# A change to a kernel

A Trainium2 kernel in Tile for eight cores. Each change is traced through the code before it is run; then its result is given, and at the end why.

## The reference

~~~python
import numpy as np
import jax
import jax.numpy as jnp
def _softmax(x, axis=-1):
    return jax.nn.softmax(x, axis=axis)
def _gelu(x):
    return jax.nn.gelu(x, approximate=True)
def _silu(x):
    return jax.nn.silu(x)
def _sigmoid(x):
    return jax.nn.sigmoid(x)
def _layernorm(x, axis=-1, eps=1e-05):
    m = jnp.mean(x, axis=axis, keepdims=True)
    v = jnp.var(x, axis=axis, keepdims=True)
    return (x - m) / jnp.sqrt(v + eps)
def _scatter_add(tgt, idx, src, axis=0):
    return tgt.at[idx].add(src)
def _segment_sum(src, seg, n):
    return jax.ops.segment_sum(src, seg, n)
kernel_name = 'mk_prb_d1_jaxref_r4_9d6eb3'
def setup_float32(seed: int=0):
    np.random.seed(seed)
    _w = jnp.asarray
    def _L0_attn_setup():
        import jax, jax.numpy as jnp
        import numpy as np
        N_HEAD = 16
        MA_K = 0.02
        LEAKY_SLOPE = 0.02
        NEG_INF = -1000000000.0
        def _heads(t, H):
            B, T, C = t.shape
            return t.reshape(B, T, H, C // H).transpose(0, 2, 1, 3)
        key = jax.random.key(0)
        k1, k2, k3, k4 = jax.random.split(key, 4)
        B, T, C = (2, 512, 256)
        x = jax.random.normal(k1, (B, T, C), dtype=jnp.float32)
        s = 1.0 / np.sqrt(C)
        W_attn = jax.random.normal(k2, (C, 2 * C), dtype=jnp.float32) * s
        W_k2 = jax.random.normal(k3, (C, C), dtype=jnp.float32) * s
        W_proj = jax.random.normal(k4, (C, C), dtype=jnp.float32) * s
        return {'x': x, 'W_attn': W_attn, 'W_k2': W_k2, 'W_proj': W_proj}
    _L0_attn_in = _L0_attn_setup()
    def _L0_ffn_setup():
        import jax, jax.numpy as jnp
        import numpy as np
        DIM = 256
        def _reference_tuple_inner(x, W_r, W_k, W_v, mu_r, mu_k):
            B, T, C = x.shape
            x_prev = jnp.concatenate([jnp.zeros((B, 1, C), x.dtype), x[:, :-1, :]], axis=1)
            xr = mu_r * x + (1.0 - mu_r) * x_prev
            xk = mu_k * x + (1.0 - mu_k) * x_prev
            r = jax.nn.sigmoid(jnp.einsum('btc,dc->btd', xr, W_r))
            k = jnp.einsum('btc,dc->btd', xk, W_k)
            k_act = jnp.square(jax.nn.relu(k))
            out = r * jnp.einsum('btc,dc->btd', k_act, W_v)
            new_state = x[:, -1, :]
            return (out, new_state)
        key = jax.random.key(0)
        ks = jax.random.split(key, 6)
        B, T, C = (8, 512, DIM)
        x = jax.random.normal(ks[0], (B, T, C), dtype=jnp.float32)
        s = 1.0 / np.sqrt(C)
        W_r = jax.random.uniform(ks[1], (C, C), jnp.float32, -s, s)
        W_k = jax.random.uniform(ks[2], (C, C), jnp.float32, -s, s)
        W_v = jax.random.uniform(ks[3], (C, C), jnp.float32, -s, s)
        mu_r = jax.random.uniform(ks[4], (C,), jnp.float32)
        mu_k = jax.random.uniform(ks[5], (C,), jnp.float32)
        return {'x': x, 'W_r': W_r, 'W_k': W_k, 'W_v': W_v, 'mu_r': mu_r, 'mu_k': mu_k}
    _L0_ffn_in = _L0_ffn_setup()
    _d = {'L0_attn_x': _L0_attn_in['x'], 'L0_attn_W_attn': _L0_attn_in['W_attn'], 'L0_attn_W_k2': _L0_attn_in['W_k2'], 'L0_attn_W_proj': _L0_attn_in['W_proj'], 'L0_ffn_W_r': _L0_ffn_in['W_r'], 'L0_ffn_W_k': _L0_ffn_in['W_k'], 'L0_ffn_W_v': _L0_ffn_in['W_v'], 'L0_ffn_mu_r': _L0_ffn_in['mu_r'], 'L0_ffn_mu_k': _L0_ffn_in['mu_k']}
    _x0 = _d['L0_attn_x']
    _d['L0_attn_x'] = jax.random.normal(jax.random.fold_in(jax.random.key(0), 1), (4, 2048, 256), dtype=_x0.dtype)
    del _x0
    return _d
def reference_float32(L0_attn_x, L0_attn_W_attn, L0_attn_W_k2, L0_attn_W_proj, L0_ffn_W_r, L0_ffn_W_k, L0_ffn_W_v, L0_ffn_mu_r, L0_ffn_mu_k):
    def _L0_attn_ref(x, W_attn, W_k2, W_proj):
        import jax, jax.numpy as jnp
        import numpy as np
        N_HEAD = 16
        MA_K = 0.02
        LEAKY_SLOPE = 0.02
        NEG_INF = -1000000000.0
        def _heads(t, H):
            B, T, C = t.shape
            return t.reshape(B, T, H, C // H).transpose(0, 2, 1, 3)
        B, T, C = x.shape
        H = N_HEAD
        d = C // H
        scale = 1.0 / jnp.sqrt(jnp.asarray(d, x.dtype))
        qk = x @ W_attn
        q, k = jnp.split(qk, 2, axis=-1)
        q = _heads(q, H)
        k = _heads(k, H)
        v = _heads(x, H)
        scores = jnp.einsum('bhtd,bhsd->bhts', q, k) * scale
        causal = jnp.tril(jnp.ones((T, T), dtype=bool))
        scores = jnp.where(causal, scores, NEG_INF)
        attn = jax.nn.softmax(scores, axis=-1)
        y = jnp.einsum('bhts,bhsd->bhtd', attn, v)
        e = v[:, :, 1:, :] - y[:, :, :-1, :]
        k2 = _heads(x[:, :-1, :] @ W_k2, H)
        q2 = q[:, :, 1:, :]
        qa = -jax.nn.leaky_relu(-q2 * scale, negative_slope=LEAKY_SLOPE)
        ka = jax.nn.sigmoid(MA_K * (k2 * scale))
        w = jnp.einsum('bhtd,bhsd->bhts', qa, ka)
        w = jnp.tril(w)
        y2 = jnp.einsum('bhts,bhsd->bhtd', w, e)
        y2 = jnp.concatenate([jnp.zeros_like(y2[:, :, :1, :]), y2], axis=2)
        def merge(t):
            return t.transpose(0, 2, 1, 3).reshape(B, T, C)
        return merge(y) @ W_proj + merge(y2) @ W_proj
    def _L0_ffn_ref(x, W_r, W_k, W_v, mu_r, mu_k):
        import jax, jax.numpy as jnp
        import numpy as np
        DIM = 256
        def _reference_tuple_inner(x, W_r, W_k, W_v, mu_r, mu_k):
            B, T, C = x.shape
            x_prev = jnp.concatenate([jnp.zeros((B, 1, C), x.dtype), x[:, :-1, :]], axis=1)
            xr = mu_r * x + (1.0 - mu_r) * x_prev
            xk = mu_k * x + (1.0 - mu_k) * x_prev
            r = jax.nn.sigmoid(jnp.einsum('btc,dc->btd', xr, W_r))
            k = jnp.einsum('btc,dc->btd', xk, W_k)
            k_act = jnp.square(jax.nn.relu(k))
            out = r * jnp.einsum('btc,dc->btd', k_act, W_v)
            new_state = x[:, -1, :]
            return (out, new_state)
        return _reference_tuple_inner(x, W_r, W_k, W_v, mu_r, mu_k)[0]
    x = L0_attn_x
    xn = _layernorm(x, axis=-1)
    x = x + _L0_attn_ref(xn, L0_attn_W_attn, L0_attn_W_k2, L0_attn_W_proj) + _L0_ffn_ref(xn, L0_ffn_W_r, L0_ffn_W_k, L0_ffn_W_v, L0_ffn_mu_r, L0_ffn_mu_k)
    return x
_drawn_inputs = setup_float32
def setup_float32(seed=0):
    import zlib
    import numpy as np
    out = dict(_drawn_inputs(seed))
    spreads = {}
    factors = {'L0_attn_W_k2': 64.0,
     'L0_ffn_W_r': 8.0,
     'L0_ffn_W_k': 8.0,
     'L0_ffn_W_v': 8.0,
     'L0_ffn_mu_r': 8.0,
     'L0_ffn_mu_k': 8.0,
     'L0_attn_W_attn': 8.0,
     'L0_attn_W_proj': 6.532}
    for name, (base, spread) in spreads.items():
        noise = np.random.default_rng([zlib.crc32(name.encode()), seed]).standard_normal(out[name].shape)
        drawn = base * np.exp(spread * noise) if base else spread * noise
        out[name] = jnp.asarray(drawn.astype(out[name].dtype))
    for name, factor in factors.items():
        out[name] = (out[name] * factor).astype(out[name].dtype)
    return out
def setup_inputs():
    return {k: jnp.asarray(v).astype(jnp.bfloat16) for k, v in setup_float32(0).items()}
def reference(**inputs):
    out = reference_float32(**{k: v.astype(jnp.float32) for k, v in inputs.items()})
    return jax.tree.map(lambda v: v.astype(jnp.bfloat16), out)
~~~

## The kernel

This version passes the check below.

~~~python
import collections
import contextlib
import ml_dtypes
import numpy as np
from concourse import mybir
import concourse.bass as bass
from concourse.kernels.custom_comms.mesh import tile_mesh_allgather_device, tile_mesh_alltoall_device
AF = mybir.ActivationFunctionType
ALU = mybir.AluOpType
AX = mybir.AxisListType
BF = mybir.dt.bfloat16
F32 = mybir.dt.float32
RG = [list(range(8))]
NEG = -1.0e30
class Ring:
    def __init__(self, n=3):
        self.n, self.i, self.free, self.pend = n, 0, [0.0] * n, []
    def take(self):
        s = self.i % self.n
        self.i += 1
        self.pend.append(s)
        return s
    def at(self, d=0):
        return self.free[(self.i + d) % self.n]
    def done(self, t):
        for s in self.pend:
            self.free[s] = t
        self.pend = []
class Lane:
    def __init__(self):
        self.q = collections.deque()
        self.ready = 0.0
def input_shard_spec():
    return {}
def kernel(tc, ins, outs):
    nc = tc.nc
    x = ins["L0_attn_x"]
    Wa, Wk2, Wp = ins["L0_attn_W_attn"], ins["L0_attn_W_k2"], ins["L0_attn_W_proj"]
    Wr, Wk, Wv = ins["L0_ffn_W_r"], ins["L0_ffn_W_k"], ins["L0_ffn_W_v"]
    mur, muk = ins["L0_ffn_mu_r"], ins["L0_ffn_mu_k"]
    out = outs[0]
    pid = nc.partition_id()
    b = pid // 2
    hf = pid % 2
    edge = np.ones((8, 16), np.float32)
    edge[0, 0:4] = 0.0
    edge_t = nc.inline_tensor(edge)
    bf = ml_dtypes.bfloat16
    r = np.arange(128)
    ident_t = nc.inline_tensor(np.eye(128, dtype=np.float32).astype(bf))
    pos = 64 * np.arange(2)[None, :, None] + (r % 64)[:, None, None]
    mlo_n = np.where(r[None, None, :] > pos, NEG, 0.0)
    mhi_n = np.where(r[None, None, :] < pos, NEG, 0.0)
    i64_n = ((r % 64)[:, None] == np.arange(64)[None, :]).astype(np.float32)
    mask_t = nc.inline_tensor(np.concatenate([mlo_n.reshape(128, 256), mhi_n.reshape(128, 256), i64_n], axis=1).astype(np.float32).astype(bf))
    kb_n = (r % 32 == 16).astype(np.float32)[:, None]
    sm_n = np.broadcast_to((r // 32)[:, None, None, None] == np.arange(4)[None, None, :, None], (128, 2, 4, 16)).reshape(128, 128)
    cf_t = nc.inline_tensor(np.concatenate([kb_n, sm_n.astype(np.float32)], axis=1).astype(np.float32))
    es = contextlib.ExitStack()
    with es:
        cst = es.enter_context(tc.sbuf_pool(name="cst", bufs=1))
        wk = es.enter_context(tc.sbuf_pool(name="wk", bufs=2))
        ptp = es.enter_context(tc.sbuf_pool(name="ptp", bufs=5))
        ps_m = es.enter_context(tc.psum_pool(name="ps_m", bufs=2))
        ps_e = es.enter_context(tc.psum_pool(name="ps_e", bufs=3))
        ps_v = es.enter_context(tc.psum_pool(name="ps_v", bufs=1))
        ring = Ring()
        def misc(shape, dt=F32):
            ring.take()
            return ps_e.tile(shape, dt, name="pe")
        xall = cst.tile([128, 4, 4, 256], BF, name="xall")
        xa = [xall[:, k] for k in range(4)]
        xv = [cst.tile([128, 4, 128], BF, name=f"xv{k}") for k in range(4)]
        wq_s = cst.tile([128, 2, 128], BF, name="wq_s")
        wk_s = cst.tile([128, 2, 128], BF, name="wk_s")
        wk2_s = cst.tile([128, 2, 128], BF, name="wk2_s")
        wp = cst.tile([128, 2, 256], BF, name="wp")
        def ld_x(k, eng):
            src = x[bass.ds(b, 1), 512 * k:512 * (k + 1), :].rearrange("o (i p) c -> p (o i) c", p=128)
            eng.dma_start(out=xa[k], in_=src)
        ident = cst.tile([128, 128], BF, name="ident")
        msk = cst.tile([128, 576], BF, name="msk")
        cf = cst.tile([128, 129], F32, name="cf")
        ld_x(0, nc.sync)
        nc.sync.dma_start(out=ident[:], in_=ident_t[:, :])
        nc.sync.dma_start(out=cf[:], in_=cf_t[:, :])
        nc.scalar.dma_start(out=wk_s[:], in_=Wa[:, bass.ds(hf * 128 + 256, 128)].rearrange("(c p) n -> p c n", p=128))
        nc.scalar.dma_start(out=wq_s[:], in_=Wa[:, bass.ds(hf * 128, 128)].rearrange("(c p) n -> p c n", p=128))
        nc.scalar.dma_start(out=msk[:], in_=mask_t[:, :])
        nc.scalar.dma_start(out=wk2_s[:], in_=Wk2[:, bass.ds(hf * 128, 128)].rearrange("(c p) n -> p c n", p=128))
        for k in range(4):
            if k:
                ld_x(k, nc.sync)
            src = x[bass.ds(b, 1), 512 * k:512 * (k + 1), bass.ds(hf * 128, 128)].rearrange("o (i p) c -> p (o i) c", p=128)
            nc.sync.dma_start(out=xv[k][:], in_=src)
        nc.sync.dma_start(out=wp[:], in_=Wp[:, :].rearrange("(c p) n -> p c n", p=128))
        wf_s = {}
        for nm, W in (("r", Wr), ("k", Wk), ("v", Wv)):
            t = cst.tile([128, 2, 256], BF, name=f"wf_s{nm}")
            nc.sync.dma_start(out=t[:], in_=W[:, :].rearrange("(c p) n -> p c n", p=128))
            wf_s[nm] = t
        mu_s = cst.tile([128, 2, 2], BF, name="mu_s")
        with nc.allow_non_contiguous_dma(reason="small"):
            nc.sync.dma_start(out=mu_s[:, 0, :], in_=mur[:].rearrange("(c p) -> p c", p=128))
            nc.sync.dma_start(out=mu_s[:, 1, :], in_=muk[:].rearrange("(c p) -> p c", p=128))
        xo = cst.tile([128, 4, 2, 256], BF, name="xo")
        for bb in range(4):
            src = x[bb, :, :].rearrange("(k t) d -> t k d", t=512)[bass.ds(pid * 64, 64), :, :]
            nc.sync.dma_start(out=xo[64 * (bb % 2):64 * (bb % 2) + 64, :, bb // 2, :], in_=src)
        xp = cst.tile([16, 256], BF, name="xp")
        nc.sync.dma_start(out=xp[0:4, :], in_=x[:, bass.ds((pid * 64 + 2047) % 2048, 1), :].rearrange("b o d -> (b o) d"))
        for k in range(1, 4):
            nc.sync.dma_start(out=xp[4 * k:4 * k + 4, :], in_=x[:, bass.ds(pid * 64 + (512 * k - 1), 1), :].rearrange("b o d -> (b o) d"))
        edge_s = cst.tile([16, 1], F32, name="edge_s")
        with nc.allow_non_contiguous_dma(reason="small"):
            nc.sync.dma_start(out=edge_s[:], in_=edge_t[bass.ds(pid, 1), :].rearrange("o p -> p o"))
        i64 = msk[:, 512:576]
        def mlo(x, q):
            return msk[64 * x:64 * x + 64, 128 * q:128 * q + 128]
        def mhi(x, q):
            return msk[64 * x:64 * x + 64, 256 + 128 * q:384 + 128 * q]
        kbias = cf[:, 0:1]
        smask = cf[:, 1:129]
        pads = {}
        for name in ("wkp", "wqp", "wk2p"):
            pads[name] = cst.tile([128, 2, 8, 32], BF, name=name)
            nc.vector.memset(pads[name][:], 0.0)
        wqp, wkp, wk2p = pads["wqp"], pads["wkp"], pads["wk2p"]
        def padw(dst, src):
            nc.vector.tensor_copy(dst[:, :, :, 0:16], src[:].rearrange("p c (h d) -> p c h d", d=16))
        mpad = cst.tile([128, 2, 4, 256], BF, name="mpad")
        nc.vector.memset(mpad[:], 0.0)
        phalf = cst.tile([128, 16], F32, name="phalf")
        nc.vector.memset(phalf[:], -0.5)
        vaug = [cst.tile([128, 4 * 8 * 17 + 32 - 17], BF, name=f"vaug{k}") for k in range(4)]
        for k in range(4):
            nc.gpsimd.memset(vaug[k][:, 16:544:17], 1.0)
            nc.gpsimd.memset(vaug[k][:, 544:], 0.0)
        vsh = cst.tile([128, 16, 128], BF, name="vsh")
        nc.gpsimd.memset(vsh[:, 15, :], 0.0)
        sbd = cst.tile([128, 4, 128], BF, name="sbd")
        qbd = [cst.tile([128, 4, 512], BF, name=f"qbd{G}") for G in range(2)]
        qbm = [cst.tile([128, 2, 512], BF, name=f"qbm{G}") for G in range(2)]
        for t in qbm:
            nc.vector.memset(t[:], 0.0)
        wqz = cst.tile([128, 2, 2, 8, 32], BF, name="wqz")
        ebt = [cst.tile([128, 128], BF, name=f"eb{i}") for i in range(2)]
        def late_memsets():
            for G in range(2):
                nc.gpsimd.memset(qbd[G][:], 0.0)
        def stats(src, n, parts, name):
            st = wk.tile([parts, n, 6], F32, name=name + "st")
            mv = cst.tile([parts, n, 2], F32, name=name + "mv")
            rs = cst.tile([parts, n], F32, name=name + "rs")
            def part(lo, hi):
                for i in range(lo, hi):
                    nc.vector.bn_stats(st[:, i, :], src[:, i, :])
                for i in range(lo, hi):
                    nc.vector.bn_aggr(mv[:, i, :], st[:, i, :])
            def fin():
                nc.vector.tensor_scalar(rs[:], mv[:, :, 1], 1e-5, None, op0=ALU.add)
                nc.gpsimd.tensor_tensor(rs[:], rs[:], phalf[0:parts, 0:n], op=ALU.pow)
            return mv, rs, part, fin
        xnT = [cst.tile([128, 2, 512], BF, name=f"xnT{k}") for k in range(4)]
        qT = [[cst.tile([128, 512], BF, name=f"qT{G}_{k}") for k in range(4)] for G in range(2)]
        qa = [[cst.tile([128, 512], BF, name=f"qa{G}_{k}") for k in range(4)] for G in range(2)]
        kT = [[cst.tile([128, 512], BF, name=f"kT{G}_{k}") for k in range(4)] for G in range(2)]
        kaT = [[cst.tile([128, 512], BF, name=f"kaT{G}_{k}") for k in range(4)] for G in range(2)]
        kat = [cst.tile([128, 4, 256], BF, name=f"kat{k}") for k in range(4)]
        vc = cst.tile([128, 16, 128], BF, name="vc")
        def prologue(k):
            mv, rs, part, fin = stats(xa[k], 4, 128, f"ln{k}")
            for i in (0, 2):
                part(i, i + 2)
                if k:
                    yield 0, 0, 850, 0
            fin()
            if k:
                yield 0, 0, 100, 1500
            if k == 0:
                padw(wkp, wk_s)
                padw(wqp, wq_s)
            xn = wk.tile([128, 4, 256], BF, name="xn")
            for i in range(4):
                nc.vector.tensor_scalar(xn[:, i, :], xa[k][:, i, :], mv[:, i, 0:1], rs[:, i:i + 1], op0=ALU.subtract, op1=ALU.mult)
                if k and i % 2 == 1:
                    yield 0, 0, 520, 0
            for i in range(4):
                nc.gpsimd.tensor_scalar(vc[:, 4 * k + i, :], xv[k][:, i, :], mv[:, i, 0:1], rs[:, i:i + 1], op0=ALU.subtract, op1=ALU.mult)
            nc.gpsimd.tensor_copy(vaug[k][:, 0:544].rearrange("p (i h d) -> p i h d", i=4, h=8)[:, :, :, 0:16], vc[:, 4 * k:4 * k + 4, :].rearrange("p i (h d) -> p i h d", d=16))
            yield
            for c in range(2):
                tp = misc([128, 512], BF)
                for i in range(4):
                    nc.tensor.transpose(tp[:, 128 * i:128 * i + 128], xn[:, i, 128 * c:128 * c + 128], ident[:])
                if k == 0 and c == 0:
                    nc.vector.tensor_copy(xnT[k][:, c, :], tp[:])
                else:
                    nc.scalar.copy(xnT[k][:, c, :], tp[:])
                yield
            def proj(w, G):
                pq = misc([128, 512], F32)
                for c in range(2):
                    nc.tensor.matmul(pq[:], w[:, c, 4 * G:4 * G + 4, :].rearrange("p h d -> p (h d)"), xnT[k][:, c, :], start=(c == 0), stop=(c == 1))
                return pq
            for G in range(2):
                pk = proj(wkp, G)
                nc.scalar.activation(kT[G][k][:], pk[:], AF.Identity, bias=kbias)
                yield
                pq = proj(wqp, G)
                if k == 0:
                    nc.vector.tensor_copy(qT[G][k][:], pq[:])
                else:
                    nc.scalar.copy(qT[G][k][:], pq[:])
                nc.scalar.activation(qa[G][k][:], pq[:], AF.Relu, scale=-0.245)
                ql = wk.tile([128, 512], BF, name="ql")
                nc.gpsimd.tensor_scalar(ql[:], qT[G][k][:], -0.005, 0.0, op0=ALU.mult, op1=ALU.add)
                nc.gpsimd.tensor_tensor(qa[G][k][:], qa[G][k][:], ql[:], op=ALU.add)
                yield
        def prologue2(k):
            for G in range(2):
                pk = misc([128, 512], F32)
                for c in range(2):
                    nc.tensor.matmul(pk[:], wk2p[:, c, 4 * G:4 * G + 4, :].rearrange("p h d -> p (h d)"), xnT[k][:, c, :], start=(c == 0), stop=(c == 1))
                nc.scalar.activation(kaT[G][k][:], pk[:], AF.Tanh, scale=0.0025)
                nc.gpsimd.tensor_scalar(kaT[G][k][:], kaT[G][k][:], 0.5, 0.5, op0=ALU.mult, op1=ALU.add)
                yield
            for i2 in range(2):
                pk = misc([128, 2, 256], F32)
                for ii in range(2):
                    i = 2 * i2 + ii
                    for c in range(2):
                        nc.tensor.matmul(pk[:, ii, :], xnT[k][:, c, 128 * i:128 * i + 128], wk2p[:, c, :, :].rearrange("p h d -> p (h d)"), start=(c == 0), stop=(c == 1))
                nc.scalar.activation(kat[k][:, 2 * i2:2 * i2 + 2, :], pk[:], AF.Tanh, scale=0.0025)
                nc.gpsimd.tensor_scalar(kat[k][:, 2 * i2:2 * i2 + 2, :], kat[k][:, 2 * i2:2 * i2 + 2, :], 0.5, 0.5, op0=ALU.mult, op1=ALU.add)
                yield
        ysb = [cst.tile([128, 4, 128], BF, name=f"ysb{k}") for k in range(4)]
        qbmd = set()
        def fill_qbm(k, G):
            if (k, G) in qbmd:
                return
            qbmd.add((k, G))
            eng = nc.vector if k == 0 else nc.gpsimd
            for g in range(4):
                eng.tensor_copy(qbm[G][32 * g:32 * g + 32, g % 2, :], qT[G][k][32 * g:32 * g + 32, :])
        def mdst(base):
            ap = bass.AP(tensor=base.tensor, offset=base.offset + 16, ap=[list(base.ap[0]), [64, 2], [160, 2]])
            return ap
        def max_items(a, n, G):
            items = []
            for i in range(a, a + n):
                k, ii = i // 4, i % 4
                L = 128 * (i + 1)
                nch = (L + 511) // 512
                mpt = wk.tile([128, 4, 4], F32, name="mpt", bufs=4)
                for c in range(nch):
                    w = min(512, L - 512 * c)
                    hs = [(0, 1, 2, 3)] if w <= 256 else [(0, 2), (1, 3)]
                    for gs in hs:
                        last = c == nch - 1
                        def pe(k=k, ii=ii, c=c, w=w, gs=gs, last=last):
                            pm = ps_m.tile([128, len(gs), 1024 // len(gs)], F32, name="pm")
                            half = len(gs) // 2
                            order = [(x * half + y, gs[x * half + y]) for y in range(half) for x in range(2)]
                            for n2, g in order:
                                rs = slice(64 * (g // 2), 64 * (g // 2) + 64)
                                nc.tensor.matmul(pm[:, n2, 0:w], qbm[G][rs, g % 2, 128 * ii:128 * ii + 128], kT[G][c][rs, 0:w], start=(n2 % half == 0), stop=True, skip_group_check=True)
                            if last:
                                for q in range(2):
                                    for n2, g in order:
                                        o = w - 128 + 64 * q
                                        nc.tensor.matmul(pm[:, n2, o:o + 64], mhi(g // 2, q), i64[64 * (g // 2):64 * (g // 2) + 64, :], start=False, stop=True, skip_group_check=True)
                            return pm
                        def dve(pm, i=i, c=c, w=w, gs=gs, mpt=mpt, nch=nch, last=last):
                            nc.vector.tensor_reduce(mpt[:, gs[0]:gs[-1] + 1:gs[1] - gs[0], c], pm[:, :, 0:w], axis=AX.X, op=ALU.max)
                            if last and gs[-1] == 3:
                                base = mpad[:, G, i % 4, :]
                                nc.vector.tensor_reduce(mdst(base), mpt[:, :, 0:nch].rearrange("p (x z) c -> p x z c", z=2), axis=AX.X, op=ALU.max, negate=True)
                        items.append((gs, pe, dve, 85 + 1.042 * w * len(gs), (len(gs) // 2) * (w + 128 * last)))
            return items
        def qaug(a, n, G):
            k, o = a // 4, 128 * (a % 4)
            qg = wk.tile([128, 2, 512], BF, name="qg", bufs=3)
            for z in range(2):
                pq = misc([128, 128 * n], F32)
                for c in range(2):
                    nc.tensor.matmul(pq[:], wqz[:, c, z, 4 * G:4 * G + 4, :].rearrange("p h d -> p (h d)"), xnT[k][:, c, o:o + 128 * n], start=(c == 0), stop=True, skip_group_check=c > 0)
                for ii in range(n):
                    nc.tensor.matmul(pq[:, 128 * ii:128 * ii + 128], mpad[:, G, (a + ii) % 4, 128 * z:128 * z + 128], ident[:], start=False, stop=True, skip_group_check=True)
                nc.scalar.copy(qg[:, z, 0:128 * n], pq[:])
            return qg
        pvb = ps_v.tile([128, 4, 4, 32], F32, name="pv")
        npv = [0]
        class ExpUnit:
            def __init__(self, a, n, G):
                self.a, self.n, self.G = a, n, G
                self.pv = None
                self.qg = None
                self.first = True
                segs = [(j, 0, n) for j in range(a)] + [(a + d, d, n - d) for d in range(n)]
                if n == 4:
                    segs[-2], segs[-1] = segs[-1], segs[-2]
                self.items = []
                cur, w = [], 0
                for (j, d, m) in segs:
                    if w + m > 4:
                        self.items.append(cur)
                        cur, w = [], 0
                    cur.append((j, d, m, w))
                    w += m
                self.items.append(cur)
                self.todo = [(st, gp) for st in range(len(self.items)) for gp in range(2)]
                self.left = len(self.todo)
                self.pts = {}
            def width(self, st):
                return 128 * sum(m for _, _, m, _ in self.items[st])
            def pick(self, gp):
                st = self.todo[0][0]
                for it in self.todo[0:2]:
                    if it[0] == st and it[1] != gp:
                        self.todo.remove(it)
                        return it
                return self.todo.pop(0)
            def kw(self, j, g):
                return kT[self.G][j // 4][64 * (g // 2):64 * (g // 2) + 64, 128 * (j % 4):128 * (j % 4) + 128]
            def pe(self, st, gp, inter):
                gs = (gp, gp + 2)
                out = []
                for g in gs:
                    ring.take()
                    out.append(ps_e.tile([128, 512], F32, name="pe"))
                mms = [(p, g, n, x) for p, g in zip(out, gs) for n, x in enumerate(self.items[st])]
                if inter:
                    mms.sort(key=lambda y: y[2])
                for p, g, n, (j, d, m, w) in mms:
                    q = self.qg[64 * (g // 2):64 * (g // 2) + 64, g % 2, :]
                    nc.tensor.matmul(p[:, 128 * w:128 * (w + m)], self.kw(j, g), q[:, 128 * d:128 * (d + m)], start=(n == 0), stop=True, skip_group_check=n > 0)
                for (j, d, m, w) in self.items[st]:
                    if j >= self.a:
                        for q in range(2):
                            for p, g in zip(out, gs):
                                o = 128 * w + 64 * q
                                nc.tensor.matmul(p[:, o:o + 64], mlo(g // 2, q), i64[64 * (g // 2):64 * (g // 2) + 64, :], start=False, stop=True, skip_group_check=True)
                return out
            def act(self, st, gp, ps):
                if st not in self.pts:
                    self.pts[st] = ptp.tile([128, 4, 512], BF, name="pt")
                w = self.width(st)
                for g2 in range(2):
                    nc.scalar.activation(self.pts[st][:, gp + 2 * g2, 0:w], ps[g2][:, 0:w], AF.Exp, scale=0.25)
            def pvmm(self, st, gp):
                a, n, G, pt = self.a, self.n, self.G, self.pts[st]
                if self.pv is None:
                    if n == 4 or npv[0] + n > 4:
                        npv[0] = 0
                    self.pv = pvb[:, npv[0]:npv[0] + n]
                    npv[0] += n
                for g in (gp, gp + 2):
                    for (j, d, m, w) in self.items[st]:
                        for ii in range(d, d + m):
                            o = 128 * (w + ii - d)
                            c = 17 * (8 * (j % 4) + 4 * G + g)
                            nc.tensor.matmul(self.pv[:, ii, g, :], pt[:, g, o:o + 128], vaug[j // 4][:, c:c + 32], start=self.first, stop=True, skip_group_check=True)
                            self.first = False
                self.left -= 1
                if self.left == 0:
                    k, o = a // 4, a % 4
                    rl = wk.tile([128, 4, 4, 1], F32, name="rl")
                    nc.vector.reciprocal(rl[:, 0:n], self.pv[:, :, :, 16:17])
                    nc.vector.tensor_tensor(ysb[k][:, o:o + n, 64 * G:64 * G + 64].rearrange("p i (g d) -> p i g d", d=16), self.pv[:, :, :, 0:16], rl[:, 0:n].to_broadcast([128, n, 4, 16]), op=ALU.mult)
                    return True
                return False
        sacc = [cst.tile([128, 128], F32, name=f"sacc{i}") for i in range(2)]
        zT = [cst.tile([128, 512], BF, name=f"zT{k}") for k in range(4)]
        ztok = [cst.tile([128, 4, 128], BF, name=f"ztok{z}") for z in range(2)]
        linw = {}
        def fill_qbd(k):
            for G in range(2):
                for g in range(4):
                    nc.gpsimd.tensor_copy(qbd[G][32 * g:32 * g + 32, g, :], qa[G][k][32 * g:32 * g + 32, :])
        def lin_w():
            while "v" not in done:
                yield 0, 0, 0, 1000
            for i in range(16):
                k, ii = i // 4, i % 4
                while ("p2", k) not in done or i > nz[0] + 2:
                    yield 0, 0, 0, 500
                if ii == 0:
                    fill_qbd(k)
                    yield 0, 0, 0, 4500
                wts = []
                for G in range(2):
                    pw = misc([128, 4, 128], F32)
                    nc.tensor.matmul(pw[:], kaT[G][k][:, 128 * ii:128 * ii + 128], qbd[G][:, :, 128 * ii:128 * ii + 128], start=True, stop=True)
                    wt = wk.tile([128, 4, 128], BF, name="wt", bufs=6)
                    nc.scalar.copy(wt[:], pw[:])
                    nc.gpsimd.affine_select(out=wt[:], in_=wt[:], compare_op=ALU.is_ge, fill=0.0, base=-1, pattern=[[0, 4], [1, 128]], channel_multiplier=-1)
                    wts.append(wt)
                    if G == 1:
                        linw[i] = wts
                    yield 260, 478, 0, 0
        nz = [0]
        def lin(i):
            k, ii = i // 4, i % 4
            while i not in linw:
                yield 0, 0, 0, 300
            eb = ebt[i % 2]
            nc.gpsimd.tensor_tensor(eb[:], ysb[k][:, ii, :], vsh[:, i, :], op=ALU.subtract)
            yield 0, 0, 0, 600
            if i < 15:
                pst = misc([128, 2, 64], F32)
                for G in range(2):
                    nc.tensor.matmul(pst[:, G, :], kat[k][:, ii, 128 * G:128 * G + 128], eb[:, 64 * G:64 * G + 64], start=(G == 0), stop=True, skip_group_check=True)
                sa = sacc[i % 2]
                if i == 0:
                    nc.scalar.copy(sa[:], pst[:].rearrange("p g d -> p (g d)"))
                else:
                    sd = wk.tile([128, 128], F32, name="sd")
                    nc.scalar.copy(sd[:], pst[:].rearrange("p g d -> p (g d)"))
                    nc.gpsimd.tensor_tensor(sa[:], sd[:], sacc[(i - 1) % 2][:], op=ALU.add)
                nc.gpsimd.tensor_tensor(sbd[:, i % 4, :], sa[:], smask, op=ALU.mult)
                yield 120, 160, 0, 0
            lin_z(i)
            nz[0] = i + 1
            yield 450, 160, 0, 500
            if i % 4 == 3:
                tp = misc([128, 512], BF)
                for i2 in range(4):
                    nc.tensor.transpose(tp[:, 128 * i2:128 * i2 + 128], ztok[k % 2][:, i2, :], ident[:])
                nc.scalar.copy(zT[k][:], tp[:])
                fin = Lane()
                fin.q.append(task(finish(k), ("fin", k)))
                lanes.insert(0, fin)
                yield 300, 478, 0, 0
        def lin_z(i):
            k, ii = i // 4, i % 4
            eb, wts = ebt[i % 2], linw[i]
            pz = misc([128, 128], F32)
            nc.tensor.matmul(pz[:], ident[:], ysb[k][:, ii, :], start=True, stop=True)
            if i > 0:
                for G in range(2):
                    nc.tensor.matmul(pz[:, 64 * G:64 * G + 64], qa[G][k][:, 128 * ii:128 * ii + 128], sbd[:, (i - 1) % 4, 64 * G:64 * G + 64], start=False, stop=True, skip_group_check=True)
            for h in range(8):
                nc.tensor.matmul(pz[:, 16 * h:16 * h + 16], wts[h // 4][:, h % 4, :], eb[:, 16 * h:16 * h + 16], start=False, stop=True, skip_group_check=True)
            nc.scalar.copy(ztok[k % 2][:, ii, :], pz[:])
        R = cst.tile([128, 8, 256], F32, name="R")
        def ffn():
            mu_f = cst.tile([128, 2, 2], F32, name="mu_f")
            mu1 = cst.tile([128, 2, 2], F32, name="mu1")
            nc.vector.tensor_copy(mu_f[:], mu_s[:])
            nc.vector.tensor_scalar(mu1[:], mu_f[:], -1.0, 1.0, op0=ALU.mult, op1=ALU.add)
            wT = {}
            for nm in ("r", "k", "v"):
                tp = misc([128, 2, 256], BF)
                for c in range(2):
                    for dd in range(2):
                        nc.tensor.transpose(tp[:, c, 128 * dd:128 * dd + 128], wf_s[nm][:, dd, 128 * c:128 * c + 128], ident[:])
                if nm == "v":
                    t = cst.tile([128, 2, 256], BF, name="wvT")
                    nc.scalar.mul(t[:], tp[:], 0.5)
                    wT["v"] = t
                else:
                    z = 0 if nm == "r" else 1
                    a = cst.tile([128, 2, 2, 256], BF, name=f"w{nm}T")
                    for c in range(2):
                        nc.scalar.activation(a[:, 0, c, :], tp[:, c, :], AF.Copy, scale=mu_f[:, z, c:c + 1])
                        nc.scalar.activation(a[:, 1, c, :], tp[:, c, :], AF.Copy, scale=mu1[:, z, c:c + 1])
                    wT[nm] = a
                yield
            xof = xo[:].rearrange("p k q d -> p (k q) d")
            mv, rs, part, fin = stats(xof, 8, 128, "lnf")
            mvp, rsp, partp, finp = stats(xp[:].unsqueeze(1), 1, 16, "lnp")
            partp(0, 1)
            finp()
            yield 0, 0, 500, 0
            for i in range(0, 8, 2):
                part(i, i + 2)
                yield 0, 0, 850, 0
            fin()
            nc.gpsimd.tensor_tensor(rsp[:], rsp[:], edge_s[:], op=ALU.mult)
            yield 0, 0, 100, 2000
            xof_n = cst.tile([128, 8, 256], BF, name="xof_n")
            for i in range(8):
                nc.vector.tensor_scalar(xof_n[:, i, :], xof[:, i, :], mv[:, i, 0:1], rs[:, i:i + 1], op0=ALU.subtract, op1=ALU.mult)
                if i % 2:
                    yield 0, 0, 520, 0
            xp_n = cst.tile([16, 256], BF, name="xp_n")
            nc.vector.tensor_scalar(xp_n[:], xp[:], mvp[:, 0, 0:1], rsp[:, 0:1], op0=ALU.subtract, op1=ALU.mult)
            xT = cst.tile([128, 2, 16, 64], BF, name="xT")
            xpT = cst.tile([128, 2, 16, 64], BF, name="xpT")
            for c in range(2):
                for q in range(2):
                    tp = misc([128, 8, 64], BF)
                    for i in range(4):
                        nc.tensor.transpose(tp[:, 2 * i:2 * i + 2, :].rearrange("p a b -> p (a b)"), xof_n[:, 4 * q + i, 128 * c:128 * c + 128], ident[:])
                    nc.scalar.copy(xT[:, c, 8 * q:8 * q + 8, :], tp[:])
                    yield
                tp = misc([128, 16], BF)
                nc.tensor.transpose(tp[:], xp_n[:, 128 * c:128 * c + 128], ident[0:16, 0:16])
                nc.vector.tensor_copy(xpT[:, c, :, 0], tp[:])
                nc.gpsimd.tensor_copy(xpT[:, c, :, 1:64], xT[:, c, :, 0:63])
            xs = [xT, xpT]
            kact = cst.tile([128, 2, 1024], BF, name="kact")
            for dd in range(2):
                for q in range(2):
                    pk = misc([128, 8, 64], F32)
                    n = 0
                    for s in range(2):
                        for c in range(2):
                            nc.tensor.matmul(pk[:], wT["k"][:, s, c, 128 * dd:128 * dd + 128], xs[s][:, c, 8 * q:8 * q + 8, :], start=(n == 0), stop=(n == 3))
                            n += 1
                    rk = wk.tile([128, 512], BF, name="rk")
                    nc.scalar.activation(rk[:], pk[:].rearrange("p a b -> p (a b)"), AF.Relu)
                    nc.gpsimd.tensor_tensor(kact[:, dd, 512 * q:512 * q + 512], rk[:], rk[:], op=ALU.mult)
                    yield
            for i2 in range(4):
                pr = misc([128, 2, 256], F32)
                for ii in range(2):
                    i = 2 * i2 + ii
                    n = 0
                    for s in range(2):
                        for c in range(2):
                            nc.tensor.matmul(pr[:, ii, :], xs[s][:, c, 2 * i:2 * i + 2, :].rearrange("p a b -> p (a b)"), wT["r"][:, s, c, :], start=(n == 0), stop=(n == 3))
                            n += 1
                th = wk.tile([128, 2, 256], F32, name="th", bufs=1)
                nc.scalar.activation(th[:], pr[:], AF.Tanh, scale=0.5)
                yield
                pf = misc([128, 2, 256], F32)
                for ii in range(2):
                    i = 2 * i2 + ii
                    for e in range(2):
                        nc.tensor.matmul(pf[:, ii, :], kact[:, e, 128 * i:128 * i + 128], wT["v"][:, e, :], start=(e == 0), stop=(e == 1))
                nc.vector.scalar_tensor_tensor(R[:, 2 * i2:2 * i2 + 2, :], th[:], 1.0, pf[:], op0=ALU.add, op1=ALU.mult)
                nc.gpsimd.tensor_tensor(R[:, 2 * i2:2 * i2 + 2, :], R[:, 2 * i2:2 * i2 + 2, :], xof[:, 2 * i2:2 * i2 + 2, :], op=ALU.add)
                yield
        zr = [cst.tile([128, 8, 64], BF, name=f"zr{k}") for k in range(4)]
        osb = [cst.tile([128, 2, 256], BF, name=f"osb{k}") for k in range(4)]
        every = [xall[:].rearrange("p k i c -> p (k i c)").rearrange("p (r f) -> p r f", r=8)] * 4
        def finish(k):
            yield 0, 0, 0, 300
            tile_mesh_alltoall_device(tc, zr[k][:], zT[k][:].rearrange("p (s t) -> p s t", s=8), replica_groups=RG)
            yield 0, 0, 0, 9000
            while "ffn" not in done:
                yield 0, 0, 0, 2000
            for q in range(2):
                po = misc([128, 256], F32)
                for b2 in range(2):
                    for h in range(2):
                        nc.tensor.matmul(po[64 * b2:64 * b2 + 64, :], zr[k][:, 4 * q + 2 * b2 + h, :], wp[:, h, :], start=(h == 0), stop=(h == 1))
                nc.vector.tensor_tensor(osb[k][:, q, :], po[:], R[:, 2 * k + q, :], op=ALU.add)
                yield 500, 0, 350, 0
            yield 0, 0, 0, 500
            tile_mesh_allgather_device(tc, every[k], osb[k][:].rearrange("p q d -> p (q d)"), "R p f -> S p R f", replica_groups=RG)
            yield 0, 0, 0, 9000
            for bb in range(4):
                q, b2 = bb // 2, bb % 2
                nc.sync.dma_start(
                    out=out[bb, 512 * k:512 * k + 512, :].rearrange("(r t) d -> t r d", t=64),
                    in_=every[k][64 * b2:64 * b2 + 64, :, 256 * q:256 * q + 256],
                )
        units = [(a, 4, G) for a in (0, 4, 8) for G in range(2)] + [(12, 4, 0), (12, 2, 1), (14, 2, 1)]
        done = set()
        pro, linl, ffnl, wl = Lane(), Lane(), Lane(), Lane()
        lanes = [pro, linl, wl, ffnl]
        def task(gen, tag):
            for c in gen:
                yield c
            done.add(tag)
        def with_wqz():
            nc.vector.memset(wqz[:], 0.0)
            for z in range(2):
                nc.vector.tensor_copy(wqz[:, :, z, z:8:2, 0:16], wq_s[:].rearrange("p c (h d) -> p c h d", d=16)[:, :, z:8:2, :])
        def vshift():
            nc.gpsimd.dma_start(out=vsh[0:127, :, :], in_=vc[1:128, :, :])
            nc.gpsimd.dma_start(out=vsh[127:128, 0:15, :], in_=vc[0:1, 1:16, :])
            padw(wk2p, wk2_s)
            late_memsets()
            yield 0, 0, 150, 0
        SEM = 190.0
        GHZ = 1.95
        class M:
            pe = act = dve = 0.0
            rg = [0.0] * 4
            row = False
            pm = [0.0, 0.0]
            pmi = 0
        m = M()
        def row_mm(g, cols, wait):
            t = max(m.pe, m.rg[g], wait)
            if not m.row:
                t = max(t, max(m.rg)) + 109
                m.row = True
            m.pe = t
            m.rg[g] = t + cols / GHZ
            return m.rg[g]
        def full_mm(dur, wait):
            t = max(m.pe, max(m.rg), wait) + (109 if m.row else 0)
            m.row = False
            m.pe = t + dur
            m.rg = [m.pe] * 4
            return m.pe
        def step(lane):
            while lane.q:
                w = ring.at()
                try:
                    c = next(lane.q[0])
                except StopIteration:
                    lane.q.popleft()
                    continue
                if c is None:
                    c = (430, 478, 0, 0)
                pe, act, dve, dly = c
                if pe:
                    e = full_mm(pe, w + SEM)
                else:
                    e = m.pe
                fin = e + SEM
                if act:
                    m.act = max(m.act, e + SEM) + act
                    fin = m.act
                if dve:
                    m.dve = max(m.dve, e + SEM) + dve
                    fin = max(fin, m.dve)
                ring.done(fin)
                lane.ready = fin + SEM + dly if pe or act or dve else max(lane.ready, e) + dly
                return True
            return False
        done.add(("p", 0))
        turns = 0
        with tc.manual_schedule(engines={mybir.EngineType.PE, mybir.EngineType.Activation, mybir.EngineType.DVE}):
            for _ in prologue(0):
                pass
            ring.done(0.0)
            for k in range(1, 4):
                pro.q.append(task(prologue(k), ("p", k)))
            pro.q.append(task(vshift(), "v"))
            for k in range(4):
                pro.q.append(task(prologue2(k), ("p2", k)))
            ffnl.q.append(task(ffn(), "ffn"))
            wl.q.append(task(lin_w(), "w"))
            with_wqz()
            ui = 0
            maxq = collections.deque()
            all_units = [ExpUnit(a, n, G) for a, n, G in units]
            expq = collections.deque(all_units)
            slot_user = {}
            pvfree = 0.0
            maxdone = {}
            cur = None
            pvq = collections.deque()
            while True:
                lanes = [l for l in lanes if l.q or l is linl]
                if not (ui < len(units) or maxq or expq or cur or pvq or any(l.q for l in lanes)):
                    break
                if not maxq and ui < len(units) and all(u is None or u.qg is not None for u in (slot_user.get((units[ui][2], i % 4)) for i in range(units[ui][0], units[ui][0] + units[ui][1]))):
                    a, n, G = units[ui]
                    for i in range(a, a + n):
                        slot_user[(G, i % 4)] = all_units[ui]
                    if a % 4 == 0 and G == 0 and a > 0:
                        while ("p", a // 4) not in done:
                            step(pro)
                    fill_qbm(a // 4, G)
                    its = max_items(a, n, G)
                    if ui + 1 < len(units) and ("p", units[ui + 1][0] // 4) in done:
                        fill_qbm(units[ui + 1][0] // 4, units[ui + 1][2])
                    for z, it in enumerate(its):
                        maxq.append((it, (a, G) if z == len(its) - 1 else None))
                    ui += 1
                if cur is None and expq and expq[0].qg is not None:
                    cur = expq.popleft()
                cand = []
                turns += 1
                assert turns < 5000
                now = m.pe
                if maxq:
                    w = max(now, m.pm[m.pmi] + SEM)
                    if not m.row:
                        w = max(w, max(m.rg)) + 109
                    cand.append((w - now - 0.5 * max(0.0, now + 1300 - m.dve), "max"))
                if cur is not None:
                    w = max(now, ring.at(0) + SEM, ring.at(1) + SEM - 250, cur.rdy)
                    if not m.row:
                        w = max(w, max(m.rg)) + 109
                    cand.append((w - now - 0.5 * max(0.0, now + 1300 - m.act) - 0, "exp"))
                for u in ([] if cur is None else []) + list(expq)[0:1]:
                    r = maxdone.get((u.a, u.G))
                    if u.qg is None and r is not None:
                        w = max(now, max(m.rg), ring.at(0) + SEM, r) + (109 if m.row else 0)
                        cand.append((w - now - 500, "qaug"))
                if pvq:
                    w = max(now, max(m.rg), pvq[0][0], pvfree if pvq[0][1].pv is None else 0.0) + (109 if m.row else 0)
                    np_ = len(pvq)
                    cand.append((w - now + 300 - 150 * np_ - (2000 if np_ >= 7 else 0), "pv"))
                for z, l in enumerate(lanes):
                    if not l.q:
                        continue
                    w = max(now, max(m.rg), ring.at(0) + SEM, l.ready) + (109 if m.row else 0)
                    age = max(0.0, now - l.ready)
                    back = (200 - 0 if l is pro else 200) - (0.12 if l is ffnl else 0.5) * age
                    cand.append((w - now + back, z))
                cost, what = min(cand, key=lambda c: c[0])
                if what == "max":
                    it, tag = maxq.popleft()
                    pm = it[1]()
                    e = max(row_mm(x, it[4], m.pm[m.pmi] + SEM) for x in range(2))
                    it[2](pm)
                    m.dve = max(m.dve, e + SEM) + it[3]
                    m.pm[m.pmi] = m.dve
                    m.pmi ^= 1
                    if tag:
                        maxdone[tag] = m.dve + 300
                elif what == "exp":
                    st, gp = cur.pick(None)
                    f = [ring.at(0), ring.at(1)]
                    ps = cur.pe(st, gp, f[1] + SEM <= max(m.pe, f[0] + SEM) + 140)
                    w = cur.width(st)
                    sl = list(ring.pend)
                    ring.pend = []
                    for z in range(2):
                        e = row_mm(z, w + (130 if st * 4 >= cur.a else 0), f[z] + SEM)
                        m.act = max(m.act, e + SEM) + 51 + 0.833 * w
                        ring.free[sl[z]] = m.act
                    cur.act(st, gp, ps)
                    pvq.append((m.act + SEM, cur, (st, gp)))
                    if not cur.todo:
                        cur = None
                elif what == "qaug":
                    u = expq[0]
                    w = ring.at()
                    u.qg = qaug(u.a, u.n, u.G)
                    e = full_mm(390 * u.n, w + SEM)
                    m.act = max(m.act, e + SEM) + 102 + 214 * u.n
                    ring.done(m.act)
                    u.rdy = m.act + SEM
                elif what == "pv":
                    for _ in range(2):
                        if not pvq or pvq[0][0] > m.pe + 300 or (pvq[0][1].pv is None and pvfree > m.pe):
                            if _:
                                break
                        r, u, it = pvq.popleft()
                        full_mm(27 * 2 * sum(x[2] for x in u.items[it[0]]), r)
                        if u.pvmm(*it):
                            m.dve = max(m.dve, m.pe + SEM) + 500
                            pvfree = m.dve + SEM
                            if u.G == 1:
                                for i in range(u.a, u.a + u.n):
                                    linl.q.append(task(lin(i), ("lin", i)))
                                linl.ready = max(linl.ready, m.dve + SEM)
                else:
                    step(lanes[what])
~~~

## The check

Each version is built for the chip and then run in the instruction-level simulator with its race detector on. The run must end, and the outputs must be finite and agree with the reference within bounds. A version can fail by a data race, a semaphore race, a deadlock, NaN or inf, wrong values, a read of memory that it has not written, or a refusal by the build. The simulator fills memory that was never written with NaN and refuses most reads of bytes that still belong to an earlier tile. Tile gives a tile its slot at its first write; tiles of one tag take their slots in the order in which the code first writes them, while other ready work may be reordered; a deadlock over slots is found when the kernel is built.

## Change 1, to the kernel above

~~~diff
--- before.py
+++ after.py
@@ -551,14 +551,13 @@
                 yield 500, 0, 350, 0
             yield 0, 0, 0, 500
             tile_mesh_allgather_device(tc, every[k], osb[k][:].rearrange("p q d -> p (q d)"), "R p f -> S p R f", replica_groups=RG)
-            yield 0, 0, 0, 9000
             for bb in range(4):
                 q, b2 = bb // 2, bb % 2
                 nc.sync.dma_start(
                     out=out[bb, 512 * k:512 * k + 512, :].rearrange("(r t) d -> t r d", t=64),
                     in_=every[k][64 * b2:64 * b2 + 64, :, 256 * q:256 * q + 256],
                 )
-        units = [(a, 4, G) for a in (0, 4, 8) for G in range(2)] + [(12, 4, 0), (12, 2, 1), (14, 2, 1)]
+        units = [(a, 2, G) for a in range(0, 16, 2) for G in range(2)]
         done = set()
         pro, linl, ffnl, wl = Lane(), Lane(), Lane(), Lane()
         lanes = [pro, linl, wl, ffnl]
@@ -696,7 +695,12 @@
                         continue
                     w = max(now, max(m.rg), ring.at(0) + SEM, l.ready) + (109 if m.row else 0)
                     age = max(0.0, now - l.ready)
-                    back = (200 - 0 if l is pro else 200) - (0.12 if l is ffnl else 0.5) * age
+                    back = 200 - (0.12 if l is ffnl else 0.5) * age
+                    kn = (units[ui - 1][0] if ui else 0) // 4 + 1
+                    if l is pro and kn < 4 and ("p", kn) not in done:
+                        back = -200 - 1.0 * age
+                    if l is ffnl and ("p", 1) not in done:
+                        back = 5000
                     cand.append((w - now + back, z))
                 cost, what = min(cand, key=lambda c: c[0])
                 if what == "max":
~~~

### Trace

1. The diff, in order.
   - `finish(k)` loses `yield 0, 0, 0, 9000` between the allgather into `every[k]` (all aliases of `xall`) and the four `nc.sync` output DMAs.
   - `units` becomes sixteen two-block units, (0,2,0), (0,2,1), (2,2,0) … (14,2,1). This touches `qbm`, `mpad`, `qg`, `pt`, `pvb`, `ysb` and the `linl` queue.
   - `back` in the lane cost changes: `pro` gets a bonus until `("p", kn)` is done, and `ffnl` waits behind a cost of 5000 until `("p", 1)`.

2. Removed yield: did it order anything? A yield only decides when the Python code emits later instructions. The DMAs read `every[k]`, which the allgather writes, so Tile holds them on that dependency. Emitted sooner, the reads of k sit still more surely before the allgather of k+1 overwrites `xall`. The first allgather must also follow every prologue read of `xall`. `finish(0)` comes from `lin(3)`, which waits for `linw`; `lin_w` waits for `"v"`, queued after prologue 3. That closes it.

3. `qbm[G]` is one buffer per G, refilled for a new k. Can a prefetch overwrite it under pending max items? At unit (2,2,1) the prefetch fills `qbm[0]` for k=1. A unit starts only under `if not maxq`, so the items of (2,2,0) are already emitted, and the current unit reads `qbm[1]`. At (4,2,0) the prefetch fills `qbm[1]`, after (2,2,1) was emitted. At (0,2,1) the next unit has k=0, and `qbmd` returns at once. Neighbours always differ in G, up to (14,2,0) and (14,2,1).

4. `mpad` slots: (0,2,0) uses 0 and 1, (2,2,0) uses 2 and 3, (4,2,0) uses 0 and 1 again. The `slot_user` test requires `qg` of (0,2,0) first, so its `qaug` reads are emitted before the overwriting reductions. That `qaug` is offered for `expq[0]` once `maxdone` is set, so the test cannot stall for ever. `qaug` reads `(a + ii) % 4` and `xnT` columns from `128 * (a % 4)`: for a=14, slots 2 and 3, columns 256 to 511.

5. Exp segments. For a=0: (0,0,2), (1,1,1), one item of width 384. For a=6: three full items of two pairs, then (6,0,2), (7,1,1). For a=14: seven full items plus the 384 one. `act` writes `0:w`, and `pvmm` reads offsets up to 383 in the short item. Every `pt` byte read was written.

6. `pvb` is 4·4·32·4 = 2048 bytes, one bank. `npv` runs 0→2, 2→4, then 4+2>4 resets to 0: halves 0:2 and 2:4 alternate. Does `start=self.first` destroy a neighbour's sum? The Trainium skill's PSUM page says `first_mm` clears bits over the bank, not data. `pvq` is first in, first out, and the next unit's exp starts only when `cur` is None, so the earlier unit's matmuls are all emitted before the clear. Its data remain for `reciprocal`. The later columns find clear bits and overwrite. VectorE reading one half while TensorE writes the other would collide, but Tile serializes same-bank pairs of two engines within a tensor.

7. Slot deadlock over `pt`, five buffers. A sixth tile's exp emitted before the first tile's last PV could be a cycle, once other PE work ahead of that PV waits for ACT too. That needs ten queued entries and another exp chosen. At `np_` = 10 the PV cost is wait + 300 − 1500 − 2000, or wait − 3200; exp goes no lower than about −650 plus its own wait. PV must therefore wait over about 2.5 µs more. The new hazard is `pvfree` at more frequent boundaries. Modelled VectorE backlog is roughly two max items of 1.1 µs, perhaps an 850 ns lane step, and 500 for the division. Each further exp moves `m.pe` on by nearly 1 µs while ACT is the bound, so the wait falls as the queue grows. This is an estimate, not a proof, but the margin is sound.

8. Other slots. `qg` lives for `cur` and one successor: two of three. `mpt` needs one of four at a time. `wt` is still held by `i > nz[0] + 2`: six.

9. `lin(i)` is queued in pairs when the G=1 unit ends; G=0 of the same a ended earlier, so `ysb[k][:, ii, :]` is complete. `lin` waits for `linw`, hence for `"v"` and `("p2", k)`; `vsh` and `kat` are emitted.

10. Lane costs: for ui=1, kn=1; at a=12, kn=4 and the bonus ends. The loop `while ("p", a // 4) not in done` still guards a=4, 8, 12. Roughly 290 max and exp turns plus polling spaced by `ready` should stay below 5000.

11. The riskiest access is the alternating `pvb` half, closed by the FIFO `pvq` and bank tracking; the `pt` queue remains a small risk of a slot deadlock. The forecast is a pass.

Verdict before the run: it passes the check (chance of passing: 83 in 100).

### Result

The version passed the check.

## Why change 1 passed

A near version gave wrong values:

~~~text
AssertionError: relative error 5.100308e-01 > 2e-2
assert 0.5100307861167382 < 0.02
~~~

From that version to this one:

~~~diff
--- before.py
+++ after.py
@@ -552,5 +552,4 @@
             yield 0, 0, 0, 500
             tile_mesh_allgather_device(tc, every[k], osb[k][:].rearrange("p q d -> p (q d)"), "R p f -> S p R f", replica_groups=RG)
-            yield 0, 0, 0, 9000
             for bb in range(4):
                 q, b2 = bb // 2, bb % 2
~~~

All four entries of `every` are one view of `xall`: `every = [xall[:].rearrange(...)...] * 4`. Each `finish(k)` gathers block k into those same bytes, then its four DMAs copy them to `out[bb, 512 * k:512 * k + 512, :]`. The finishes sit in separate lanes (`lanes.insert(0, fin)`), so any `yield` lets another one emit code.

In the near version `yield 0, 0, 0, 9000` stands between gather and DMAs. There a second finish can emit its gather into `xall` first. Tile tracks dependencies in the order the code issues accesses, so the first finish's DMAs then depend on the newer gather and store another block's finite data: ordered, no race, wrong values. The message, `relative error 5.100308e-01`, fits that; which blocks met is not named (likely neighbours held back together by `while "ffn" not in done`).

Without the yield, gather and reads are emitted in one `step`, so no other gather can fall between them in program order; the next gather is a later write of bytes still being read. In the first kernel the same yield stood; only its emission timing, with other units and lane costs, kept finishes apart. The deciding rule comes from the code and Tile's access tracking.

On a chip. No chip run of this version is shown, and a pass in the simulator leaves that open.

The trace in hindsight. Step 2 decided it: "the reads of k sit still more surely before the allgather of k+1 overwrites `xall`". Its waiting on peers' remote writes rests on the unprinted gather helper.

Step 7 is false twice. "needs ten queued entries": nine suffice, the first tile's last entry plus two each for four more tiles. PV cost there is wait + 300 − 1350 − 2000, or wait − 3050. "exp goes no lower than about −650": the term is 0.5·(now + 1300 − `m.act`), larger whenever `m.act` is behind `now`.

The pass settles the slot-deadlock doubt and the 5000-turn limit for this schedule. Step 11 named `pvb` riskiest; the near run shows it was the shared `xall`.

To carry over. When generator tasks share one buffer, check every `yield` between the write and its reads: another task may emit a write there, and dependency tracking will then faithfully order the reads after the wrong data.
